# A change to a kernel

A Trainium2 kernel in raw Bass. Each change is traced through the code before it is run; then its result is given, and at the end why.

## The inputs

From the reference program:

~~~python
kernel_name = 'mk_xattn_ffn_d1_seqx_r4_7cbf67'
~~~

The reference program's inputs, by name, type and shape:

~~~text
x: float32 [32, 256, 256]
ctx_1024: float32 [32, 256, 256]
L0_xattn_Wq1: float32 [256, 512]
L0_xattn_Wk1: float32 [256, 512]
L0_xattn_Wv1: float32 [256, 512]
L0_xattn_Wq2: float32 [256, 512]
L0_xattn_Wk2: float32 [256, 512]
L0_xattn_Wv2: float32 [256, 512]
L0_xattn_alpha_attn: float32 []
L0_xattn_Wout: float32 [512, 256]
L0_xattn_bout: float32 [256]
L0_ffn_gate_w: float32 [16, 256]
L0_ffn_w1: float32 [16, 256, 128]
L0_ffn_w3: float32 [16, 256, 128]
L0_ffn_w2: float32 [16, 128, 256]
~~~

## The kernel

This version passes the check below. Parts that the changes do not touch are left out, as marked.

~~~python
import math
from contextlib import ExitStack
import concourse.bass as bass
from concourse import mybir
F32 = mybir.dt.float32
F32R = mybir.dt.float32r
U32 = mybir.dt.uint32
I32 = mybir.dt.int32
BF16 = mybir.dt.bfloat16
ALU = mybir.AluOpType
ACT = mybir.ActivationFunctionType
AX = mybir.AxisListType
P = 128
TOP_K = 4
EPS = 1e-5
HEAD_DIM = 64
# ... lines 17 to 19 left out
def flat(ap):
    names = " ".join("abcd"[:len(ap.shape) - 1])
    return ap.rearrange(f"p {names} -> p ({names})")
def spread(ap, axis, shape):
    return ap.unsqueeze(axis).to_broadcast(shape)
# ... lines 25 to 28 left out
def xattn_moe_kernel(nc, x, ctx, Wq1, Wk1, Wv1, Wq2, Wk2, Wv2, alpha_attn, Wout, bout,
                     gate_w, w1, w3, w2, out):
    B, S, D = x.shape
    INNER = Wq1.shape[1]
    E, _, I = w1.shape
    KT = D // P
    ST = S // P
    PAIRS = INNER // P
    STEPS = 2 * PAIRS
# ... lines 38 to 40 left out
    TOKENS = B * S
    TT = TOKENS // P
    GROUP = 2 * P
    REGION = TOKENS
    ROW = D + 4
    GROUPS = TOKENS * TOP_K // GROUP + E
    MOST = TOKENS // GROUP
# ... lines 48 to 54 stand in the diff
    assert math.frexp(SCALE)[0] == 0.5
    assert GROUPS % LOADS == 0 and GROUPS >= 3 * LOADS
    ROUTER_STEPS = 20
    x_rows = nc.dram_tensor("x_rows", [E * REGION + E * GROUP, ROW], F32, kind="Internal").ap()
    y_rows = nc.dram_tensor("y_rows", [DUMP + 2 * E * GROUP, D], F32, kind="Internal").ap()
    mid_rows = nc.dram_tensor("mid_rows", [TOKENS, D], F32, kind="Internal").ap()
    with ExitStack() as stack:
        def sb(name, shape, dt=F32, stack=stack):
            return stack.enter_context(nc.sbuf_tensor(name, shape, dt))
        def ps(name, shape, dt=F32, stack=stack):
            return stack.enter_context(nc.psum_tensor(name, shape, dt))
        def sem(name):
            return stack.enter_context(nc.semaphore(name))
# ... lines 68 to 72 left out
        ident = sb("ident", [P, P])
        before = sb("before", [P, P], BF16)
# ... lines 75 to 79 left out
        expert = sb("expert", [P, E])
        region = sb("region", [P, E])
        base = sb("base", [P, E])
        target = sb("target", [P, ST, TOP_K])
        table_row = sb("table_row", [1, 2, TC * P], I32)
        fills = sb("fills", [P, MOST])
        tri = sb("tri", [P, E, E])
# ... lines 87 to 92 stand in the diff
            qT = [[sb(f"qT{d}_{part}", [P, PAIRS, S], F32R, a) for part in ("hi", "lo")] for d in range(2)]
            kT = [[sb(f"kT{d}_{part}", [P, PAIRS, S], F32R, a) for part in ("hi", "lo")] for d in range(2)]
            val = [sb(f"val{d}", [P, ST, INNER], stack=a) for d in range(2)]
            rowsT = [[sb(f"rowsT{i}_{part}", [P, KT, S], F32R, a) for part in ("hi", "lo")] for i in range(2)]
# ... lines 97 to 101 left out
            x_mid = sb("x_mid", [P, ST, D], stack=a)
# ... lines 103 to 105 left out
            routed = sb("routed", [P, ST, TOP_K, ROW], stack=a)
# ... lines 107 to 133 left out
            full = small("full", [P, E])
# ... lines 135 to 140 left out
            table_f = small("table_f", [P, 2, FIRST])
        with ExitStack() as later:
            wgu_lo = sb("wgu_lo", [P, E, KT, 2, I], F32R, later)
# ... lines 144 to 154 stand in the diff
                past = plan("past", [P, E])
                pastn = plan("pastn", [P, E])
                tail = plan("tail", [P, E])
                usedn = plan("usedn", [P, E])
                texp = plan("texp", [P, 1])
                tstart = plan("tstart", [P, 1])
# ... lines 161 to 167 stand in the diff
            actT = [[sb(f"actT_hi{i}", [P, 2, P], F32R, later), sb(f"actT_lo{i}", [P, 2, P], F32R, later)]
                    for i in range(2)]
            y_out = [sb(f"y_out{i}", [P, 2, D], stack=later) for i in range(4)]
# ... lines 171 to 175 left out
        with ExitStack() as a:
            p_s = ps("p_s", [P, 4, 2 * S], stack=a)
            p_pt = ps("p_pt", [P, 2, 2 * S], stack=a)
            p_av = ps("p_av", [P, 2 * S], stack=a)
            p_x = ps("p_x", [P, 2 * S], stack=a)
        p_xt = ps("p_xt", [P, 2, 2, KT, P])
        p_gu = ps("p_gu", [P, 2, 2, 2 * I])
        p_at = ps("p_at", [P, 2, 512])
        p_y = ps("p_y", [P, 2, 2, D])
        sems = {}
        def new(*names):
            for n in names:
                sems[n] = sem(n)
            return [sems[n] for n in names] if len(names) > 1 else sems[names[0]]
        LATE_SLOTS = E // 2 + E // 4
        early_in = [sem(f"early_in{i}") for i in range(4)]
        middle_in = sem("middle_in")
        late_in = [sem(f"late_in{i}") for i in range(LATE_SLOTS)]
# ... lines 194 to 202 stand in the diff
        z_back = sem("z_back")
        out_stored = sem("out_stored")
        consts_set, al_set, early_hi, early_lo, middle_hi, late_lo, gate_t, gate_hi, gate_lo = new(
# ... lines 206 to 209 left out
        scores_done, nmx_set, exp_done, inv_set, normed_p = new(
# ... lines 211 to 213 left out
        stats_set, mv_set, ve_set, rstd_set, ln1_set, ln2_set, x_res_set = new(
            "stats_set", "mv_set", "ve_set", "rstd_set", "ln1_set", "ln2_set", "x_res_set")
        moe_t, moeT_hi, moeT_lo, logits_done, logits_read, router_step, router_exp, places_done, copies_set = new(
            "moe_t", "moeT_hi_set", "moeT_lo_set", "logits_done", "logits_read", "router_step", "router_exp",
            "places_done", "copies_set")
        plan_step = new("plan_step")
# ... lines 220 to 251 left out
        MIDDLE = len(middle)
        late = []
# ... lines 254 to 259 left out
        LATE = len(late)
        def arrived(pieces, slots, n):
            return 16 * sum(len(pieces[m][1]) for m in range(n % slots, n + 1, slots))
        def norm1(b):
            return 1 if isinstance(b, int) and b == 0 else 2 * b
        def norm2(b, cur):
            return 2 * b + 1 if cur else 2 * b
# ... lines 267 to 281 left out
        def stage_a(eng, body):
            body(-1, True, False, False, False)
            body(0, True, True, False, False)
            body(1, True, True, True, False)
            with eng.Fori(2, B - 1) as b:
                body(b, True, True, True, True)
            body(B - 1, False, True, True, True)
            body(B, False, False, True, True)
            body(B + 1, False, False, False, True)
        def stage_b(eng, body, before=0, after=3):
            for j in range(-before, LOADS):
                body(j, j % LOADS)
            with eng.Fori(1, GROUPS // LOADS - 1) as q:
                for r in range(LOADS):
                    body(LOADS * q + r, r)
            for j in range(GROUPS - LOADS, GROUPS + after):
                body(j, j % LOADS)
# ... lines 299 to 304 stand in the diff
            eng.dma_start(to[:, :, D:ROW].bitcast(I32), pad_target[:, n, :, :],
                          allow_slow_non_contiguous=True).then_inc(filled, 16)
        FILLED = 32 * E
        LAST_ROW = E * REGION + (E - 1) * GROUP
# ... lines 309 to 314 stand in the diff
            if isinstance(batches, int) and batches > B - 2:
                eng.wait_ge(last_sent, 16 * ST * TOP_K * (batches - (B - 2)))
        @block.sync
        def _(sp):
            sp.dma_start(rows[:, :, :], ctx_dram[0]).then_inc(ctx_landed, 16)
            sp.dma_start(gate_rows[:, :], gate_w).then_inc(const_in, 16)
            sp.dma_start(bias[:, :], bout.rearrange("(a n) -> a n", a=1).to_broadcast([P, D])).then_inc(const_in, 16)
            sp.dma_start(al[:, 0:1], alpha_attn.rearrange("(a n) -> a n", a=1).to_broadcast([P, 1])).then_inc(const_in, 16)
# ... lines 323 to 359 left out
            sp.wait_ge(proj_done, PROJS * B)
            for n in range(LATE):
                load_piece(late, n, late_in[n])
            rows_gone(sp, B - 2)
# ... lines 364 to 369 stand in the diff
            rows_gone(sp, B)
            sp.wait_ge(table_set, 1)
# ... lines 372 to 375 left out
            def next_group(q, r):
                wait_alone(sp, xg_t, LOADS * (q - 1) + r + 1)
                sp.wait_ge(y_sent[r % 4], 32 * (LOADS // 4 * (q - 1) + r // 4 + 1))
                load_group(LOADS * q + r, r)
# ... lines 380 to 385 stand in the diff
                    if LOADS * (q - 1) + r < Z_AHEAD:
                        load_z(LOADS * (q - 1) + r, z_back)
            with sp.Fori(3, GROUPS // LOADS) as q:
                for r in range(LOADS):
                    next_group(q, r)
            for i in range(4):
                sp.wait_ge(y_sent[i], 32 * (GROUPS // 4))
# ... lines 393 to 399 left out
        def _(pool):
# ... lines 401 to 404 left out
            pool.affine_select(out=ident[:, :], in_=ident[:, :], compare_op=ALU.not_equal, fill=1.0,
                               base=0, pattern=[[-1, P]], channel_multiplier=1).then_inc(consts_set, 1)
            pool.affine_select(out=before[:, :], in_=before[:, :], compare_op=ALU.is_gt, fill=0.0,
                               base=0, pattern=[[1, P]], channel_multiplier=-1).then_inc(consts_set, 1)
            pool.iota(pad_target[:, :, :, :], [[GROUP, 2 * E], [P, 2], [0, ROW - D]], base=DUMP, channel_multiplier=1).then_inc(consts_set, 1)
            pool.memset(mhalf[:, :], -0.5).then_inc(consts_set, 1)
            for t, pattern, start, mult in (
# ... lines 412 to 420 left out
                pool.iota(t, pattern, base=start, channel_multiplier=mult,
                          allow_small_or_imprecise_dtypes=True).then_inc(consts_set, 1)
            pool.wait_ge(const_in, 16 * N_CONST)
# ... lines 424 to 433 stand in the diff
                for h, t in [(h, t) for h in heads for t in range(ST)]:
                    g = 2 * h + t
                    pool.tensor_tensor(pr[:, h, t, :], pr[:, h, t, :], rc[:, g:g + 1].to_broadcast([P, S]),
# ... lines 437 to 455 stand in the diff
                if prev and not cur:
# ... lines 457 to 470 stand in the diff
                    normalise(b, 2)
                    normalise(b, 3)
# ... lines 473 to 487 left out
        def _(act):
# ... lines 489 to 520 left out
            def exps(b, u, tiles=range(4)):
                act.wait_ge(nmx_set, STEPS * b + u + 1)
                wait(act, pt_done, 2 * (STEPS * b + u - 1))
                wait(act, inv_set, STEPS * b + u - 1)
# ... lines 525 to 529 left out
            def iteration(b, nxt, cur, prev, old):
                pb = b - 1
# ... lines 532 to 538 stand in the diff
                    proj_evac(b, 1, flat(qT[0][0][:, 2:4, :]))
                    proj_evac(b, 3, flat(kT[1][0][:, 2:4, :]))
                    proj_evac(b, 8, flat(qT[1][0][:, 0:2, :]))
# ... lines 542 to 575 left out
                    exps(b, 4, (0, 1))
                if prev:
# ... lines 578 to 583 stand in the diff
                    middle_piece(b, 0, 5)
                if nxt:
                    proj_evac(b + 1, 2, flat(kT[1][0][:, 0:2, :]))
                    act.wait_ge(x_t, b + 2)
                    act.copy(flat(rowsT[1][0][:, :, :]), p_pt[:, 0, :]).then_inc(rowsT_hi, 1)
# ... lines 589 to 595 left out
                    middle_piece(b, 0, 8)
                if prev:
# ... lines 598 to 603 stand in the diff
                if cur:
                    probsT_out(b, 5)
                    exps(b, 7)
            def context_hi(b):
                act.wait_ge(ctx_t, b + 1)
# ... lines 609 to 619 stand in the diff
                    act.wait_ge(xg_t, j + 2)
                    wait(act, gu_done, j)
                    act.copy(flat(xgT[i][0][:, :, :, :]), flat(p_xt[:, i, :, :, :])).then_inc(xgT_hi, 1)
                if exists(j - 1):
                    i = (r + 1) % 2
                    act.wait_ge(gu_done, j)
                    wait(act, act_t, j - 2)
                    act.activation(gated[i][:, :, :], p_gu[:, i, :, 0:I], ACT.Tanh, scale=0.5).then_inc(tanh_done, 1)
                if exists(j - 3):
                    i = (r + 1) % 2
                    act.wait_ge(act_t, j - 2)
                    wait(act, down_done, j - 4)
                    act.copy(flat(actT[i][0][:, :, :]), p_at[:, i, 0:2 * P]).then_inc(actT_hi, 1)
                if exists(j - 5):
                    i, o = (r + 1) % 2, (r - 5) % 4
# ... lines 635 to 641 stand in the diff
            act.wait_ge(out_stored, 16 * B)
        @block.vector
        def _(dve):
            dve.wait_ge(al_set, 1)
            dve.tensor_scalar(alphas[:, 0:1], al[:, 1:2], 0.5, 0.5, ALU.mult, ALU.add).then_inc(al_set, 1)
            dve.tensor_scalar(alphas[:, 1:2], al[:, 1:2], -0.5, 0.5, ALU.mult, ALU.add).then_inc(al_set, 1)
# ... lines 648 to 655 left out
            def norm_stats(n, src):
                for t in range(ST):
                    last = dve.bn_stats(stats[:, t, :], src[:, t, :])
# ... lines 659 to 665 left out
            def norm_apply(n, src, dst, done):
                dve.wait_ge(rstd_set, n)
                for t in range(ST):
                    last = dve.tensor_scalar(dst(t), src[:, t, :], mv[:, t, 0:1], rstd[:, t:t + 1],
                                             ALU.subtract, ALU.mult)
                last.then_inc(done, 1)
            def late_pieces(first, end):
                for n in range(first, end):
                    dve.wait_ge(late_in[n], arrived(late, LATE_SLOTS, n))
                    slot, _, hi, lo = late[n]
                    dve.tensor_tensor(lo, slot, hi.bitcast(F32), ALU.subtract).then_inc(late_lo, 1)
# ... lines 677 to 714 left out
            def route(m):
# ... lines 716 to 718 left out
                dve.tensor_tensor(place[:, :, :], p_x[:, 64:64 + ST * E].rearrange("p (t e) -> p t e", t=ST),
                                  spread(base[:, :], 1, [P, ST, E]), ALU.add).then_inc(router_step, 1)
                dve.wait_ge(router_step, step + 14)
                dve.tensor_tensor(base[:, :], p_x[:, 96:96 + E], base[:, :], ALU.add).then_inc(router_step, 1)
                dve.tensor_tensor(onehot[:, :, :, :], onehot[:, :, :, :], spread(place[:, :, :], 2, TE),
                                  ALU.mult).then_inc(router_step, 1)
# ... lines 725 to 732 stand in the diff
            def row_max(b, u):
                dve.wait_ge(scores_done, STEPS * b + nth_scores(u))
                i = u % 2
                wait(dve, exp_done, 4 * (STEPS * b + u - 1))
                dve.tensor_reduce(nmx[i][:, :], p_s[:, 2 * i:2 * i + 2, :].rearrange("p h (t k) -> p (h t) k", t=ST),
                                  AX.X, ALU.max, negate=True).then_inc(nmx_set, 1)
            def normalise(b, u):
                i = u % 2
                dve.wait_ge(exp_done, 4 * (STEPS * b + u + 1))
                wait(dve, normed_p, 4 * (STEPS * b + u - 1))
                dve.reciprocal(inv[i][:, :], sums[i][:, :]).then_inc(inv_set, 1)
# ... lines 744 to 747 left out
            def early_rest(m):
                dve.wait_ge(early_hi, m + 1)
                slot, _, hi, lo, factor = early[m]
# ... lines 751 to 776 left out
            def first_rows():
# ... lines 778 to 786 left out
                dve.tensor_tensor(past_f[:, :, :], past_f[:, :, :], spread(full[:, :], 1, FE),
                                  ALU.mult).then_inc(first_step, 1)
                dve.tensor_tensor(used[:, :], used[:, :], full[:, :], ALU.min).then_inc(first_step, 1)
                dve.tensor_scalar(trow_f[:, :], table_f[:, 1, :], float(REGION), None, ALU.mult).then_inc(first_step, 1)
                dve.wait_ge(first_step, 13)
                dve.tensor_reduce(tstart_f[:, :], past_f[:, :, :], AX.X, ALU.add).then_inc(first_step, 1)
                dve.wait_ge(first_step, 14)
                dve.tensor_tensor(tstart_f[:, :], first_no[:, :], tstart_f[:, :], ALU.subtract).then_inc(first_step, 1)
# ... lines 795 to 807 stand in the diff
                    proj_rest(b, 7, half(kT[0], 1))
                if old:
# ... lines 810 to 816 left out
                if prev:
                    probsT_out(pb, STEPS - 2)
                if cur:
# ... lines 820 to 826 stand in the diff
                    normalise(b, 1)
                    proj_rest(b, 9, half(qT[1], 1))
                    row_max(b, 2)
                    probsT_out(b, 0)
                    row_max(b, 3)
# ... lines 832 to 838 stand in the diff
                    dve.tensor_tensor(flat(x_mid[:, :, :]), p_x[:, :], flat(x_res[:, :, :]),
# ... lines 840 to 849 stand in the diff
                if cur and not nxt:
                    first_counts()
# ... lines 852 to 863 left out
                if nxt:
                    dve.wait_ge(ctx_t, b + 2)
                    norm_apply(norm1(b + 1), x_in, lambda t: rows[:, t, :], ln1_set)
                if cur:
# ... lines 868 to 874 stand in the diff
                if cur:
                    row_max(b, 5)
                    normalise(b, 4)
                if nxt:
                    dve.wait_ge(rowsT_hi, 2 * b + 4)
                    dve.tensor_tensor(flat(rowsT[1][1][:, :, :]), p_pt[:, 0, :],
                                      flat(rowsT[1][0][:, :, :]).bitcast(F32), ALU.subtract).then_inc(rowsT_lo, 1)
# ... lines 882 to 888 stand in the diff
                    late_pieces(0, 1)
# ... lines 890 to 895 left out
                if prev:
                    router_top(pb)
                if nxt:
# ... lines 899 to 940 stand in the diff
                    dve.wait_ge(xgT_hi, j + 2)
                    dve.tensor_tensor(flat(xgT[i][1][:, :, :, :]), flat(p_xt[:, i, :, :, :]),
                                      flat(xgT[i][0][:, :, :, :]).bitcast(F32), ALU.subtract).then_inc(xgT_lo, 1)
                if exists(j - 1):
                    dve.wait_ge(tanh_done, j)
                    dve.scalar_tensor_tensor(gated[i][:, :, :], gated[i][:, :, :], 1.0, p_gu[:, i, :, 0:I],
                                             ALU.add, ALU.mult).then_inc(gate_step, 1)
                    dve.wait_ge(gate_step, j)
                    dve.tensor_tensor(gated[i][:, :, :], p_gu[:, i, :, I:2 * I], gated[i][:, :, :],
# ... lines 950 to 960 stand in the diff
                    dve.wait_ge(z_back, 16 * Z_AHEAD)
                for k in range(TOP_K):
                    for t in range(ST):
                        if k:
                            dve.wait_ge(z_step, ST * TOP_K * b + ST * k + t - 1)
                        dve.scalar_tensor_tensor(z[b][:, t, :], y_in[b % 4][:, t, k, :],
                                                 share[:, ST * b + t, k:k + 1], z[b][:, t, :],
                                                 ALU.mult, ALU.add).then_inc(z_step, 1)
        @block.tensor
        def _(pe):
            pe.wait_ge(consts_set, 17)
            pe.wait_ge(const_in, 16 * N_CONST)
            for k in range(KT):
                last = pe.transpose(p_x[:, k * E:(k + 1) * E], gate_rows[:, k * P:(k + 1) * P], ident[0:E, 0:E])
            last.then_inc(gate_t, 1)
            PASSES = ((0, 0), (0, 1), (1, 0))
            def transpose_rows(dst, src):
                for k in range(KT):
                    for t in range(ST):
                        mm = pe.transpose(dst[:, k * S + t * P:k * S + (t + 1) * P],
                                          src(t)[:, k * P:(k + 1) * P], ident[:, :])
                return mm
# ... lines 983 to 1063 left out
            def attend(b, u):
# ... lines 1065 to 1071 left out
                for k in range(ST):
                    for h in range(2):
                        r = HEAD_DIM * h
                        c = p * P + r
                        mm = pe.matmul(p_av[r:r + HEAD_DIM, 0:S], val[d][:, k, c:c + HEAD_DIM], probsT[u % 2][:, h, k, :],
# ... lines 1077 to 1079 left out
            def context_t(b):
# ... lines 1081 to 1085 left out
                transpose_rows(p_x, lambda t: rows[:, t, :]).then_inc(ctx_t, 1)
            def rows_t(b):
                pe.wait_ge(ln1_set, b + 1)
                wait(pe, pt_out_a, STEPS * (b - 1) + 4)
                transpose_rows(p_pt[:, 0, :], lambda t: rows[:, t, :]).then_inc(x_t, 1)
            def moe_rows_t(m, cur):
# ... lines 1092 to 1098 stand in the diff
                if part == 0 and old:
                    pe.wait_ge(router_step, ROUTER_STEPS * (b - 1) + 15)
                if isinstance(b, int) and b == 0:
                    pe.wait_ge(wout_in, 16)
                for t, c in OUT_PARTS[part]:
                    mm = pe.matmul(p_x[:, t * D:(t + 1) * D], attnT[:, c, t * P:(t + 1) * P], wout[:, c, :],
# ... lines 1105 to 1128 left out
            def iteration(b, nxt, cur, prev, old):
# ... lines 1130 to 1174 left out
                if cur:
# ... lines 1176 to 1178 left out
                    scores(b, 4)
                    scores(b, 5)
# ... lines 1181 to 1186 stand in the diff
                    project(b + 1, 2)
# ... lines 1188 to 1193 stand in the diff
                    else:
                        pe.wait_ge(attn_out, PAIRS * b + 1)
# ... lines 1196 to 1201 left out
                    if prev:
                        pe.wait_ge(router_step, ROUTER_STEPS * pb + 1)
                    probs_t(b, 4)
                if nxt:
                    project(b + 1, 6)
# ... lines 1207 to 1222 stand in the diff
                return pe.value_load(table_row[0:1, 1, bass.ds(j, 1)], min_val=0, max_val=E - 1)
            experts = {}
# ... lines 1225 to 1236 stand in the diff
                    pe.wait_ge(xg_in[(r + 2) % LOADS], xg_loads(j + 2, r + 2))
                    wait(pe, xgT_lo, j + 1)
                    for n in range(2):
                        for k in range(KT):
                            mm = pe.transpose(p_xt[:, i, n, k, :], xg[(r + 2) % LOADS][:, n, k * P:(k + 1) * P], ident[:, :])
                    mm.then_inc(xg_t, 1)
                if exists(j):
                    experts[r] = expert_of(j)
                    pe.wait_ge(xgT_lo, j + 1)
                    wait(pe, act_set, j - 1)
                    for n in range(2):
                        m = 0
                        for k in range(KT):
                            for h, a in PASSES:
                                mm = pe.matmul(p_gu[:, i, n, :], xgT[i][h][:, n, k, :],
                                               wgu[a][:, bass.ds(experts[r], 1), k, :, :].rearrange("p e g i -> p (e g i)"),
                                               start=(m == 0), stop=(m == 5))
                                m += 1
                    mm.then_inc(gu_done, 1)
# ... lines 1256 to 1261 stand in the diff
                if exists(j - 4):
                    pe.wait_ge(actT_lo, j - 3)
                    wait(pe, y_set, j - 5)
                    for n in range(2):
                        for m, (h, a) in enumerate(PASSES):
                            mm = pe.matmul(p_y[:, i, n, :], actT[i][h][:, n, :],
                                           wdn[a][:, bass.ds(experts[(r - 4) % LOADS], 1), :].rearrange("p e d -> p (e d)"),
                                           start=(m == 0), stop=(m == 2))
# ... lines 1270 to 1276 stand in the diff
def kernel(**inputs):
    import numpy as _np
# ... lines 1279 to 1292 left out
~~~

## The check

Each version is built for the chip and then run in the instruction-level simulator with its race detector on. The run must end, and the outputs must be finite and agree with the reference within bounds. A version can fail by a data race, a semaphore race, a deadlock, NaN or inf, wrong values, a read of memory that it has not written, or a refusal by the build. The simulator fills memory that was never written with NaN and refuses most reads of bytes that still belong to an earlier tile. The race detector takes semaphore waits and drains, with what follows from them, as order. Queue order serves between TensorE's matmuls and transposes, except in the row-tile case below; on another engine it does not order a compute instruction's write after an earlier compute instruction's read, whatever the distance. It also counts as data races, when nothing orders them, two engines on one PSUM bank and 32-partition quadrant, reads included; two matmuls from different row tiles of one tiling mode into one bank and quadrant; and two Pool instructions in which different Q7 cores both read or both write the same 16 partitions, the cores being counted from each operand's start partition. A wait on an engine's compute instruction covers its earlier compute instructions. Most reads of SBUF or PSUM bytes last written under another tensor's name are refused, padding included.

## Change 1, to the kernel above

~~~diff
--- before.py
+++ after.py
@@ -48,7 +48,7 @@
     DUMP = TOKENS * TOP_K
     PIECE = KT * INNER
     LOADS = 16
-    FIRST = LOADS // 2
+    FIRST = 3 * LOADS // 4
     Z_AHEAD = 24
     TC = -(-GROUPS // P)
     assert B > E + 2 and S == 2 * P and D == 2 * P and INNER == 4 * P and I == P and B >= 4 and B % 4 == 0
@@ -87,6 +87,8 @@
         group_no = sb("group_no", [P, 1])
         place_no = sb("place_no", [P, 1])
         used = sb("used", [P, E])
+        left = sb("left", [P, E])
+        counted = sb("counted", [P, E])
         first_row = sb("first_row", [1, 2, FIRST], I32)
         with ExitStack() as a:
             wp = [sb("wp_hi", [P, 6, KT, INNER], F32R, a), sb("wp_lo", [P, 6, KT, INNER], F32R, a)]
@@ -144,11 +146,13 @@
             wdn_lo = sb("wdn_lo", [P, E, D], F32R, later)
             wgu = [wgu_hi, wgu_lo]
             wdn = [wdn_hi, wdn_lo]
-            xg_more = [sb(f"xg{i}", [P, 2, ROW], stack=later) for i in range(LOADS // 2, LOADS)]
+            xg_more = sb("xg_more", [P, LOADS // 2, 2, ROW], stack=later)
+            assert LOADS - FIRST == 4 and ST * TOP_K == 8
+            routed_last = xg_more[:, FIRST - LOADS // 2:, :, :].rearrange("p (t a) b r -> p t (a b) r", t=ST)
             with ExitStack() as planning:
                 plan = lambda name, shape, dt=F32: sb(name, shape, dt, planning)
                 count = plan("count", [P, E])
-                over = plan("over", [P, E, MOST])
+                over = plan("over", [P, E, 3])
                 ngroups = plan("ngroups", [P, E])
                 trin = plan("trin", [P, E, E])
                 ends = plan("ends", [P, E])
@@ -161,7 +165,8 @@
                 table = plan("table", [P, 2, TC])
             z_first = [sb(f"z_ahead{i}", [P, ST, D], stack=later) for i in range(11)]
             sb("filler", [P, PAIRS * S * 8 + ST * INNER * 2 - LOADS // 2 * 2 * ROW - 11 * ST * D], stack=later)
-            xg = [sb(f"xg{i}", [P, 2, ROW], stack=later) for i in range(LOADS // 2)] + xg_more
+            xg = [sb(f"xg{i}", [P, 2, ROW], stack=later) for i in range(LOADS // 2)]
+            xg += [xg_more[:, i, :, :] for i in range(LOADS // 2)]
             xgT = [[sb(f"xgT_hi{i}", [P, 2, KT, P], F32R, later), sb(f"xgT_lo{i}", [P, 2, KT, P], F32R, later)]
                    for i in range(2)]
             gated = [sb(f"gated{i}", [P, 2, I], stack=later) for i in range(2)]
@@ -194,9 +199,10 @@
         wout_in = new("wout_in")
         const_in, x_landed, ctx_landed, mid_stored, rows_sent = new(
             "const_in", "x_landed", "ctx_landed", "mid_stored", "rows_sent")
-        pads_filled, table_t, table_set = new("pads_filled", "table_t", "table_set")
+        pads_filled, table_set = new("pads_filled", "table_set")
         last_sent, first_step, first_set = new("last_sent", "first_step", "first_set")
         spares_filled = new("spares_filled")
+        late_lo_down = new("late_lo_down")
         xg_in = [sem(f"xg_in{i}") for i in range(LOADS)]
         y_sent = [sem(f"y_sent{i}") for i in range(4)]
         y_back = [sem(f"y_back{i}") for i in range(4)]
@@ -299,6 +305,7 @@
         def exists(j):
             return not isinstance(j, int) or 0 <= j < GROUPS
         PLAN = 15
+        TABLE_AT = 5
         def fill_pad(eng, first, n, filled):
             to = x_rows[first:first + GROUP, :].rearrange("(n p) d -> p n d", p=P)
             eng.dma_start(to[:, :, 0:D], spread(bias[:, :], 1, [P, 2, D])).then_inc(filled, 16)
@@ -309,6 +316,8 @@
         def load_rows(eng, r, row):
             eng.dma_start(xg[r][:, :, 0:D + 1],
                           x_rows[bass.ds(row, GROUP), 0:D + 1].rearrange("(n p) d -> p n d", p=P)).then_inc(xg_in[r], 16)
+        def rows_to_send(m):
+            return routed_last if isinstance(m, int) and m == B - 1 else routed
         def rows_gone(eng, batches):
             wait(eng, rows_sent, 16 * ST * TOP_K * min(batches, B - 2) if isinstance(batches, int)
                  else 16 * ST * TOP_K * batches)
@@ -364,6 +373,8 @@
             sp.wait_ge(x_res_set, B)
             sp.wait_ge(first_set, 1)
             for r in range(FIRST):
+                if r == LOADS // 2:
+                    sp.wait_ge(scores_done, STEPS * B)
                 load_rows(sp, r, sp.value_load(first_row[0:1, 0, r:r + 1], min_val=0, max_val=LAST_ROW))
             iteration(B, False, True)
             sp.wait_ge(spares_filled, FILLED)
@@ -380,6 +391,7 @@
             def load_z(b, landed):
                 sp.dma_start(z[b][:, :, :], mid_dram[b]).then_inc(landed, 16)
             sp.wait_ge(mid_stored, 16 * B)
+            sp.wait_ge(table_set, 2)
             for q in (1, 2):
                 for r in range(LOADS):
                     next_group(q, r)
@@ -424,10 +436,10 @@
             def rsqrt(n):
                 pool.wait_ge(ve_set, n)
                 pool.tensor_tensor(rstd[:, :], ve[:, :], mhalf[:, :], ALU.pow).then_inc(rstd_set, 1)
-            def send(i, last):
+            def send(i, to_send, last):
                 t, k = i // TOP_K, i % TOP_K
                 pool.indirect_dma_start(x_rows, bass.IndirectOffsetOnAxis(ap=slot_i[:, t, k:k + 1], axis=0),
-                                        routed[:, t, k, :], None).then_inc(last_sent if last else rows_sent, 16)
+                                        to_send[:, t, k, :], None).then_inc(last_sent if last else rows_sent, 16)
             def normalise(b, u, heads=(0, 1)):
                 pool.wait_ge(inv_set, STEPS * b + u + 1)
                 pr, rc = probs[u % 2], inv[u % 2]
@@ -437,19 +449,24 @@
                                        ALU.mult).then_inc(normed_p, 1)
             def iteration(b, nxt, cur, prev, old):
                 last = isinstance(b, int) and b >= B
-                if prev:
-                    normalise(b - 1, STEPS - 1, (0,))
+                to_send = rows_to_send(b - 2)
+                if prev:
+                    normalise(b - 1, STEPS - 1, (0,) if cur else (0, 1))
+                if prev and not cur:
+                    pool.memset(routed_last[:, :, :, D + 1:ROW], 0.0).then_inc(consts_set, 1)
+                if last:
+                    pool.wait_ge(consts_set, 18)
                 if old:
                     pool.wait_ge(pads_filled, FILLED)
                     wait_alone(pool, router_step, ROUTER_STEPS * (b - 1))
                     wait_alone(pool, copies_set, b - 1)
                     for i in range(2):
-                        send(i, last)
-                if prev:
+                        send(i, to_send, last)
+                if prev and cur:
                     normalise(b - 1, STEPS - 1, (1,))
                 if old:
                     for i in range(2, 5):
-                        send(i, last)
+                        send(i, to_send, last)
                 if cur:
                     normalise(b, 0)
                     normalise(b, 1)
@@ -457,14 +474,20 @@
                     rsqrt(norm2(b, cur))
                 if old:
                     for i in range(5, 7):
-                        send(i, last)
+                        send(i, to_send, last)
                 if cur:
                     wait(pool, mid_set, b)
                     pool.wait_ge(x_landed, 16 * (b + 1))
                     pool.tensor_tensor(x_res[:, :, :], x_in[:, :, :], spread(bias[:, :], 1, [P, ST, D]),
                                        ALU.add).then_inc(x_res_set, 1)
                 if old:
-                    send(7, last)
+                    send(7, to_send, last)
+                if prev and not cur:
+                    pool.wait_ge(middle_hi, MIDDLE)
+                    for n in range(E // 2, E // 2 + 2):
+                        pool.wait_ge(late_in[n], arrived(late, LATE_SLOTS, n))
+                        slot, _, hi, lo = late[n]
+                        pool.tensor_tensor(lo, slot, hi.bitcast(F32), ALU.subtract).then_inc(late_lo_down, 1)
                 if prev and cur:
                     rsqrt(norm2(b, cur))
                 if cur:
@@ -532,7 +555,7 @@
                 if cur:
                     proj_evac(b, 0, flat(qT[0][0][:, 0:2, :]))
                     middle_piece(b, 1, 9)
-                if old:
+                if old and (prev or cur):
                     copies(b - 2, 0)
                     copies(b - 2, 1)
                 if cur:
@@ -578,6 +601,11 @@
                     act.wait_ge(moe_t, pb + 1)
                     wait(act, logits_done, pb)
                     act.copy(flat(moeT[0][:, :, :]), p_av[:, :]).then_inc(moeT_hi, 1)
+                if prev and not cur:
+                    act.wait_ge(mid_stored, 16 * B)
+                    group(-1, LOADS - 1)
+                    group(0, 0)
+                    copies(pb, 0)
                 if cur:
                     probsT_out(b, 3)
                     exps(b, 4, (2, 3))
@@ -598,6 +626,8 @@
                     act.wait_ge(logits_read, pb + 1)
                     wait(act, router_step, ROUTER_STEPS * pb)
                     act.activation(pexp[:, :, :], lexp[:, :, :], ACT.Exp).then_inc(router_exp, 1)
+                if prev and not cur:
+                    copies(pb, 1)
                 if nxt:
                     proj_evac(b + 1, 6, flat(kT[0][0][:, 0:2, :]))
                     proj_evac(b + 1, 7, flat(kT[0][0][:, 2:4, :]))
@@ -609,11 +639,10 @@
                 act.copy(flat(rowsT[0][0][:, :, :]), p_x[:, :]).then_inc(rowsT_hi, 1)
             def copies(m, t):
                 act.wait_ge(ln2_set, m + 1)
-                ins = act.copy(routed[:, t, 1:TOP_K, 0:D], spread(routed[:, t, 0, 0:D], 1, [P, TOP_K - 1, D]))
+                to_send = rows_to_send(m)
+                ins = act.copy(to_send[:, t, 1:TOP_K, 0:D], spread(to_send[:, t, 0, 0:D], 1, [P, TOP_K - 1, D]))
                 if t == ST - 1:
                     ins.then_inc(copies_set, 1)
-            stage_a(act, iteration)
-            act.wait_ge(mid_stored, 16 * B)
             def group(j, r):
                 if exists(j + 1):
                     i = (r + 1) % 2
@@ -635,7 +664,8 @@
                     act.wait_ge(down_done, j - 4)
                     wait(act, y_sent[o], 8 * (j - 5 - o))
                     act.copy(flat(y_out[o][:, :, :]), flat(p_y[:, i, :, :])).then_inc(y_set, 1)
-            stage_b(act, group, before=1, after=5)
+            stage_a(act, iteration)
+            stage_b(act, group, before=-1, after=5)
             for b in range(B):
                 act.wait_ge(z_step, ST * TOP_K * (b + 1))
                 act.dma_start(out_dram[b], z[b][:, :, :]).then_inc(out_stored, 16)
@@ -725,8 +755,10 @@
                 dve.wait_ge(router_step, step + 16)
                 dve.tensor_reduce(slotf[:, :, :], onehot[:, :, :, :], AX.X, ALU.add).then_inc(router_step, 1)
                 dve.wait_ge(router_step, step + 17)
+                if isinstance(m, int) and m == B - 1:
+                    rows_gone(dve, m)
                 dve.tensor_copy(slot_i[:, :, :], slotf[:, :, :]).then_inc(router_step, 1)
-                dve.tensor_copy(routed[:, :, :, D].bitcast(I32), target[:, :, :]).then_inc(router_step, 1)
+                dve.tensor_copy(rows_to_send(m)[:, :, :, D].bitcast(I32), target[:, :, :]).then_inc(router_step, 1)
                 dve.wait_ge(router_step, step + 19)
                 dve.tensor_scalar(target[:, :, :], target[:, :, :], float(S * TOP_K), None,
                                   ALU.add).then_inc(router_step, 1)
@@ -795,13 +827,18 @@
                 dve.wait_ge(first_step, 15)
                 dve.scalar_tensor_tensor(table_f[:, 0, :], tstart_f[:, :], float(GROUP), trow_f[:, :],
                                          ALU.mult, ALU.add).then_inc(first_step, 1)
-                dve.wait_ge(first_step, 16)
+                dve.tensor_tensor(left[:, :], full[:, :], used[:, :], ALU.subtract).then_inc(first_step, 1)
+                dve.scalar_tensor_tensor(counted[:, :], full[:, :], float(GROUP), region[:, :],
+                                         ALU.mult, ALU.add).then_inc(first_step, 1)
+                dve.wait_ge(first_step, 18)
                 dve.tensor_copy(first_row[:, :, :], table_f[0:1, :, :]).then_inc(first_set, 1)
             def iteration(b, nxt, cur, prev, old):
                 pb = b - 1
                 if old:
                     router_onehot(b - 2)
                     router_chosen(b - 2)
+                if old and not prev:
+                    group(0, 0)
                 if prev:
                     normalise(pb, STEPS - 1)
                 if cur:
@@ -820,7 +857,7 @@
                     row_max(b, 1)
                 if prev:
                     if not cur:
-                        late_pieces(1, 4)
+                        late_pieces(1, 2)
                     probsT_out(pb, STEPS - 1)
                 if cur:
                     normalise(b, 0)
@@ -832,7 +869,7 @@
                     normalise(b, 2)
                 if prev:
                     if not cur:
-                        late_pieces(4, 7)
+                        late_pieces(2, 6)
                     dve.wait_ge(outp_done, pb + 1)
                     dve.wait_ge(x_res_set, pb + 1)
                     wait(dve, mid_stored, 16 * pb)
@@ -840,10 +877,9 @@
                                       ALU.add).then_inc(mid_set, 1)
                     dve.wait_ge(mid_set, pb + 1)
                     norm_stats(norm2(b, cur), x_mid)
-                    if not cur:
-                        late_pieces(7, 8)
-                    rows_gone(dve, pb)
-                    norm_apply(norm2(b, cur), x_mid, lambda t: routed[:, t, 0, 0:D], ln2_set)
+                    if cur:
+                        rows_gone(dve, pb)
+                    norm_apply(norm2(b, cur), x_mid, lambda t: rows_to_send(pb)[:, t, 0, 0:D], ln2_set)
                 if cur:
                     probsT_out(b, 1)
                     normalise(b, 3)
@@ -868,7 +904,7 @@
                     probsT_out(b, 3)
                 if prev:
                     if not cur:
-                        late_pieces(8, 9)
+                        late_pieces(6, 7)
                     dve.wait_ge(moeT_hi, pb + 1)
                     dve.tensor_tensor(flat(moeT[1][:, :, :]), p_av[:, :],
                                       flat(moeT[0][:, :, :]).bitcast(F32), ALU.subtract).then_inc(moeT_lo, 1)
@@ -882,7 +918,8 @@
                     proj_rest(b + 1, 2, half(kT[1], 0))
                 if prev:
                     if not cur:
-                        late_pieces(9, 10)
+                        group(-1, LOADS - 1)
+                        late_pieces(7, 8)
                     read_logits(pb)
                 if cur and not nxt:
                     first_rows()
@@ -899,42 +936,42 @@
                     proj_rest(b + 1, 6, half(kT[0], 0))
                 if cur:
                     probsT_out(b, 5)
-            stage_a(dve, iteration)
             n_steps = [0]
             def planned(ins):
                 n_steps[0] += 1
                 ins.then_inc(plan_step, 1)
                 dve.wait_ge(plan_step, n_steps[0])
-            dve.wait_ge(router_step, ROUTER_STEPS * B)
-            planned(dve.scalar_tensor_tensor(count[:, :], base[:, :], float(1 - GROUP), region[:, :],
-                                             ALU.add, ALU.subtract))
-            planned(dve.tensor_tensor(over[:, :, :], spread(count[:, :], 2, [P, E, MOST]),
-                                      spread(fills[:, :], 1, [P, E, MOST]), ALU.is_gt))
-            dve.tensor_scalar(count[:, :], count[:, :], -1.0, 0.0, ALU.add, ALU.max)
-            planned(dve.tensor_reduce(ngroups[:, :], over[:, :, :], AX.X, ALU.add))
-            planned(dve.tensor_tensor(ngroups[:, :], ngroups[:, :], used[:, :], ALU.subtract))
-            planned(dve.tensor_tensor(trin[:, :, :], tri[:, :, :], spread(ngroups[:, :], 1, [P, E, E]), ALU.mult))
-            dve.tensor_tensor(count[:, :], count[:, :], region[:, :], ALU.add)
-            planned(dve.tensor_reduce(ends[:, :], trin[:, :, :], AX.X, ALU.add))
-            dve.tensor_scalar(tail[:, :], expert[:, :], place_no[:, 0:1], None, ALU.is_equal)
-            planned(dve.tensor_scalar(past[:, :], ends[:, :], group_no[:, 0:1], None, ALU.is_le))
-            planned(dve.tensor_reduce(texp[:, :], past[:, :], AX.X, ALU.add))
-            dve.tensor_tensor(tail[:, :], tail[:, :], count[:, :], ALU.mult)
-            dve.tensor_tensor(pastn[:, :], past[:, :], ngroups[:, :], ALU.mult)
-            planned(dve.tensor_scalar(usedn[:, :], expert[:, :], texp[:, 0:1], None, ALU.is_equal))
-            planned(dve.tensor_tensor(usedn[:, :], usedn[:, :], used[:, :], ALU.mult))
-            dve.tensor_tensor(pastn[:, :], usedn[:, :], pastn[:, :], ALU.subtract)
-            dve.tensor_copy(table[:, 1, 1:2], place_no[:, :])
-            planned(dve.tensor_scalar(table[:, 1, 0:1], texp[:, :], float(E - 1), None, ALU.min))
-            dve.tensor_reduce(table[:, 0, 1:2], tail[:, :], AX.X, ALU.add)
-            planned(dve.tensor_reduce(tstart[:, :], pastn[:, :], AX.X, ALU.add))
-            planned(dve.tensor_tensor(tstart[:, :], tstart[:, :], group_no[:, :], ALU.add))
-            dve.tensor_scalar(texp[:, :], texp[:, :], float(REGION), None, ALU.mult)
-            planned(dve.tensor_scalar(tstart[:, :], tstart[:, :], float(GROUP), None, ALU.mult))
-            planned(dve.tensor_tensor(table[:, 0, 0:1], tstart[:, :], texp[:, :], ALU.add))
-            assert n_steps[0] == PLAN
-            dve.wait_ge(table_t, 1)
-            dve.tensor_copy(flat(table_row[:, :, :]), p_x[0:1, 0:2 * TC * P]).then_inc(table_set, 1)
+            def plan_counts():
+                dve.wait_ge(router_step, ROUTER_STEPS * B)
+                planned(dve.scalar_tensor_tensor(count[:, :], base[:, :], float(1 - GROUP), counted[:, :],
+                                                 ALU.add, ALU.subtract))
+                planned(dve.tensor_tensor(over[:, :, :], spread(count[:, :], 2, [P, E, 3]),
+                                          spread(fills[:, 0:3], 1, [P, E, 3]), ALU.is_gt))
+                dve.tensor_scalar(tail[:, :], expert[:, :], place_no[:, 0:1], None, ALU.is_equal)
+                planned(dve.tensor_reduce(ngroups[:, :], over[:, :, :], AX.X, ALU.add))
+                planned(dve.tensor_tensor(ngroups[:, :], ngroups[:, :], left[:, :], ALU.add))
+            def plan_ends():
+                planned(dve.tensor_tensor(trin[:, :, :], tri[:, :, :], spread(ngroups[:, :], 1, [P, E, E]), ALU.mult))
+                dve.scalar_tensor_tensor(count[:, :], base[:, :], float(-GROUP), region[:, :], ALU.add, ALU.max)
+                planned(dve.tensor_reduce(ends[:, :], trin[:, :, :], AX.X, ALU.add))
+            def plan_experts():
+                planned(dve.tensor_scalar(past[:, :], ends[:, :], group_no[:, 0:1], None, ALU.is_le))
+                dve.tensor_tensor(tail[:, :], tail[:, :], count[:, :], ALU.mult)
+                planned(dve.tensor_reduce(texp[:, :], past[:, :], AX.X, ALU.add))
+                dve.tensor_tensor(pastn[:, :], past[:, :], ngroups[:, :], ALU.mult)
+                dve.tensor_copy(table[:, 1, 1:2], place_no[:, :])
+                planned(dve.tensor_scalar(usedn[:, :], expert[:, :], texp[:, 0:1], None, ALU.is_equal))
+                planned(dve.tensor_tensor(usedn[:, :], usedn[:, :], used[:, :], ALU.mult))
+                dve.tensor_reduce(table[:, 0, 1:2], tail[:, :], AX.X, ALU.add)
+                planned(dve.tensor_tensor(pastn[:, :], usedn[:, :], pastn[:, :], ALU.subtract))
+            def plan_rows():
+                planned(dve.tensor_reduce(tstart[:, :], pastn[:, :], AX.X, ALU.add))
+                dve.tensor_scalar(table[:, 1, 0:1], texp[:, :], float(E - 1), None, ALU.min)
+                planned(dve.tensor_tensor(tstart[:, :], tstart[:, :], group_no[:, :], ALU.add))
+                dve.tensor_scalar(texp[:, :], texp[:, :], float(REGION), None, ALU.mult)
+                planned(dve.tensor_scalar(tstart[:, :], tstart[:, :], float(GROUP), None, ALU.mult))
+                planned(dve.tensor_tensor(table[:, 0, 0:1], tstart[:, :], texp[:, :], ALU.add))
+                assert n_steps[0] == PLAN
             def group(j, r):
                 i = (r + 1) % 2
                 if exists(j + 1):
@@ -950,11 +987,23 @@
                                       ALU.mult).then_inc(act_set, 1)
                 if exists(j - 3):
                     dve.wait_ge(actT_hi, j - 2)
+                    if isinstance(j, int) and j in (TABLE_AT + 1, TABLE_AT + 2):
+                        v = j - TABLE_AT - 1
+                        dve.tensor_copy(table_row[:, v, :], p_at[0:1, i, 2 * P:2 * P + TC * P]).then_inc(table_set, 1)
                     dve.tensor_tensor(flat(actT[i][1][:, :, :]), p_at[:, i, 0:2 * P],
                                       flat(actT[i][0][:, :, :]).bitcast(F32), ALU.subtract).then_inc(actT_lo, 1)
-                if isinstance(j, int) and j in (-1, 0):
-                    late_pieces(LATE - 1 + j, LATE + j)
-            stage_b(dve, group, before=1, after=3)
+                if isinstance(j, int) and j == 1:
+                    late_pieces(LATE - 2, LATE - 1)
+                    plan_counts()
+                elif isinstance(j, int) and j == 2:
+                    late_pieces(LATE - 1, LATE)
+                    plan_ends()
+                elif isinstance(j, int) and j == 3:
+                    plan_experts()
+                elif isinstance(j, int) and j == 4:
+                    plan_rows()
+            stage_a(dve, iteration)
+            stage_b(dve, group, before=-1, after=3)
             for b in range(B):
                 dve.wait_ge(y_back[b % 4], 16 * (b // 4 + 1 + max(0, (b - Z_AHEAD) // 4 + 1)))
                 if b == 0:
@@ -1092,7 +1141,7 @@
                 pe.wait_ge(ln2_set, m + 1)
                 if cur:
                     pe.wait_ge(attn_out, PAIRS * (m + 1) + 1)
-                transpose_rows(p_av, lambda t: routed[:, t, 0, 0:D]).then_inc(moe_t, 1)
+                transpose_rows(p_av, lambda t: rows_to_send(m)[:, t, 0, 0:D]).then_inc(moe_t, 1)
             OUT_PARTS = ([(0, 0), (0, 1), (0, 2)], [(0, 3), (1, 0), (1, 1), (1, 2), (1, 3)])
             def out_project(b, part, old=True):
                 pe.wait_ge(attn_out, PAIRS * (b + 1) - 1 + part)
@@ -1181,6 +1230,9 @@
                     probs_half(b, 2, 1)
                 if prev:
                     moe_rows_t(pb, cur)
+                if prev and not cur:
+                    group(-2, LOADS - 2)
+                    group(-1, LOADS - 1)
                 if cur:
                     probs_t(b, 3)
                 if nxt:
@@ -1188,6 +1240,8 @@
                     rows_t(b + 1)
                 if prev:
                     logits(pb, cur)
+                if prev and not cur:
+                    group(0, 0)
                 if cur:
                     if prev:
                         pe.wait_ge(moeT_lo, b)
@@ -1207,16 +1261,6 @@
                     project(b + 1, 7)
                 if cur:
                     probs_t(b, 5)
-            stage_a(pe, iteration)
-            def transpose_table():
-                pe.wait_ge(plan_step, PLAN)
-                for v in range(2):
-                    for c in range(TC):
-                        mm = pe.transpose(p_x[0:1, (v * TC + c) * P:(v * TC + c + 1) * P], table[:, v, c:c + 1],
-                                          ident[:, :])
-                mm.then_inc(table_t, 1)
-            pe.wait_ge(middle_hi, MIDDLE)
-            pe.wait_ge(first_set, 1)
             def expert_of(j):
                 if isinstance(j, int) and j < FIRST:
                     return pe.value_load(first_row[0:1, 1, j:j + 1], min_val=0, max_val=E - 1)
@@ -1225,12 +1269,14 @@
             def group(j, r):
                 i = r % 2
                 if isinstance(j, int) and j == 0:
-                    transpose_table()
+                    pe.wait_ge(middle_hi, MIDDLE)
+                    pe.wait_ge(first_set, 1)
+                    pe.wait_ge(late_lo, E // 2)
+                elif isinstance(j, int) and j == 4:
                     pe.wait_ge(late_lo, LATE - 2)
-                elif isinstance(j, int) and j == 4:
-                    pe.wait_ge(late_lo, LATE)
+                    pe.wait_ge(late_lo_down, 2)
                 elif isinstance(j, int) and j == FIRST:
-                    pe.wait_ge(table_set, 1)
+                    pe.wait_ge(table_set, 2)
                 if exists(j - 4) and r < 4:
                     experts[(r - 4) % LOADS] = expert_of(j - 4)
                 if exists(j + 2):
@@ -1256,6 +1302,11 @@
                 if exists(j - 2):
                     pe.wait_ge(act_set, j - 1)
                     wait(pe, actT_lo, j - 3)
+                    if isinstance(j, int) and j in (TABLE_AT, TABLE_AT + 1):
+                        v = j - TABLE_AT
+                        pe.wait_ge(plan_step, PLAN)
+                        for c in range(TC):
+                            pe.transpose(p_at[0:1, i, (2 + c) * P:(3 + c) * P], table[:, v, c:c + 1], ident[:, :])
                     for n in range(2):
                         mm = pe.transpose(p_at[:, i, n * P:(n + 1) * P], gated[i][:, n, :], ident[:, :])
                     mm.then_inc(act_t, 1)
@@ -1270,7 +1321,8 @@
                     mm.then_inc(down_done, 1)
             def xg_loads(j, r):
                 return 16 // LOADS * (j - r % LOADS) + 16
-            stage_b(pe, group, before=2, after=4)
+            stage_a(pe, iteration)
+            stage_b(pe, group, before=-1, after=4)
 _INS = ['x', 'ctx_1024', 'L0_xattn_Wq1', 'L0_xattn_Wk1', 'L0_xattn_Wv1', 'L0_xattn_Wq2', 'L0_xattn_Wk2',
         'L0_xattn_Wv2', 'L0_xattn_alpha_attn', 'L0_xattn_Wout', 'L0_xattn_bout', 'L0_ffn_gate_w', 'L0_ffn_w1',
         'L0_ffn_w3', 'L0_ffn_w2']
~~~

### Trace

1. The hunks in order.
   - FIRST goes 8 → 12. Permanent `left` and `counted` [P,16] appear. `xg_more` becomes one tensor, `routed_last` views its last four slots, and `over` shrinks to 3.
   - `xg` is rebuilt from the slices of `xg_more`. Semaphore `table_t` goes and `late_lo_down` comes.
   - TABLE_AT = 5 and `rows_to_send` are added.
   - SP waits for `scores_done` before slot 8, and for `table_set` 2 before the z loads.
   - Pool sends from `to_send`, clears the pad columns (`consts_set` 18), and makes late pieces 8 and 9.
   - ACT runs groups -1 and 0 and the last copies inside iteration B.
   - DVE gains a `rows_gone` in `route`, moves late pieces, groups and plan, and adds two first steps.
   - PE runs groups -2, -1 and 0 in iteration B, and transposes the table into `p_at`.

2. Constants. `late_in[n]` is indexed up to LATE-1, and the old late calls end at 10 plus two, so LATE = 12 and E = 16. ROW = 260. GROUPS is a multiple of LOADS = 16, and LOADS - FIRST = 4, as asserted.

3. Does `routed_last` have the right form? `xg_more[:, 4:, :, :]` is [P,4,2,260]. Splitting t=2 gives a=2, and (a b)=4=TOP_K. The view is contiguous and keeps the tensor's name, so a later load or send meets no foreign name.

4. What does it lie over? wp_hi and wp_lo are 24576 bytes each, the same 48 KiB as wgu_lo (32 KiB) plus wdn_lo (16 KiB). The filler formula balances xg_more, z_first and filler against qT, kT and val. Slots 8-11 are the first 8320 bytes of that range and slots 12-15 the next 8320: qT[1] and 256 bytes of kT[0].
   - SP waits `scores_done, STEPS * B` before slot 8, so PE has finished reading q and k.
   - The Pool memset follows `normalise(B-1, 7)`, which waits `inv_set`. That follows `exp_done`, `nmx_set` and the last `scores_done`.
   - Both are ordered.

5. Are all bytes of a `routed_last` row written before the send? `norm_apply` writes k=0 columns 0..255, ACT copies k=1..3, and DVE writes column 256 for all k. Pool writes D+1:ROW and waits `consts_set, 18`: PE's 17 plus this one. Pool then waits `router_step` 20B and `copies_set` B for iteration B+1. ACT makes copies_set B in iteration B with `copies(pb, 1)`, and `old and (prev or cur)` prevents a second increment in B+1. Complete.

6. Are `slot_i` and `routed` safe without `rows_gone(dve, B-1)` in the norm? The norm now writes the other buffer. `route(B-1)` calls `rows_gone(dve, B-1)`, which waits last_sent ≥ 16·8·1 = 128 before writing slot_i. The eight sends of batch B-2 are the first to use last_sent. Those of B-1 cannot start before router_step 20B, so no other increment can meet the wait. Slots 12-15 are loaded only after `rows_gone(sp, B)`, 256, which ends every read of `routed_last`.

7. Could SP's new wait on scores hang? Scores of B-1 need x_mid work up to B-2. DVE there waits `mid_stored, 16 * pb` with pb=B-2. The store of B-1 comes later, in SP's `iteration(B, False, True)`, and no score waits on it. No cycle shows.

8. Iteration B across the engines.
   - PE group(-2) transposes slot 0 into p_xt bank 0, and group(-1) slot 1 into bank 1. The old readers of p_s there are ACT and DVE. PE has waited ln2_set B, which follows DVE's exp_done wait, so both are done.
   - ACT group(-1) waits xg_t 1 and gives xgT_hi 1. ACT group(0) waits xg_t 2, which PE gives before `logits`.
   - DVE computes moeT_lo, then group(-1) (xgT_lo 1), then late piece 7 (late_lo 8), then `read_logits`.
   - PE does logits after group(-1) and then group(0), waiting late_lo 8 and xgT_lo 1. All are supplied.
   - ACT's `mid_stored, 16 * B` needs SP's store after mid_set B, which DVE sets before ln2. No cycle.

9. Does early xgT land on a live stage-A tensor such as moeT? The tensors declared on lines 97 to 105 and the small ones are partly left out, so the overlay of xgT cannot be formed. x_mid is covered by the mid_stored wait. `routed` already had its last sends in flight beside the old first groups. What else lies under xgT stays open.

10. Late pieces. DVE makes 0, 1, 2-5, 6, 7, then 10 after group 1 and 11 after group 2: ten in all. Pool makes 8 and 9 on `late_lo_down`. PE waits 8 at j=0, then 10 and 2 at j=4, where wdn is first used. Pool waits `middle_hi` for hi and `late_in` for the data, and SP issued those loads after proj_done. DVE group(2) needs PE only to group 1, so j=4 cannot hang. The slot addresses are left out.

11. Plan arithmetic. first_step gains two: 16 → 18, matching the wait. `left` = full - used. The new count subtracts 256·full as well, so three comparisons must cover the rest. A remainder of at most 255 plus 256 per uncounted batch gives at most 1023 rows even for three batches, hence three full groups. The tail max(base-256, region) equals the old max(n-256, 0)+region.

12. Plan steps: 4+2+5+4 = 15 = PLAN. Unmarked writes: `tail` is covered by the ngroups step, `count` by ends, `tail*count` by texp, and `pastn` by usedn. `table[:, 1, 0:1]` reads texp, and the waited tstart add stands before texp is scaled. The Trainium skill's Vector engine page says DRAIN does not make a same-engine read-after-write safe; here each has a semaphore.

13. Table through p_at. PE j=5 writes bank half i=1, columns 256-511, row 0. DVE at j=6 has i=1, waits actT_hi 4 (after act_t 4) and copies. PE j=6 and DVE j=7 use i=0.
    - PE's next write to half 1, at j=7, waits actT_lo 4, incremented after the copy.
    - ACT's read of the bank precedes actT_hi, so ACT and DVE never share it, as the Trainium skill's PSUM page requires.
    - Nothing accumulates in p_at, so cleared bits do no harm.
    - plan_step 15 comes after DVE group(4), which needs PE only to group 3.

14. Users of the table. SP needs row 0 only (table_set 1), and DVE's write of row 1 is disjoint. PE group(10) wants slot 12, after DVE group(6). PE at j=12 waits 2. z loads over the plan tensors wait table_set 2, which follows PE's read of table. p_y bank 6 is first written at j=4 and bank 7 at j=5, after late_lo 10 from DVE, which follows DVE's last p_x reads.

15. Python order: `stage_a` is now called after `group`, `expert_of` and `xg_loads` exist. `before=-1` starts stage B at 1, so on ACT, DVE and PE no group is missed or doubled.

16. No fault follows from the printed lines. The riskiest new access is the reuse of slots 12-15 as send rows, closed by the inv_set chain before the memset and by `rows_gone(sp, B)` before the loads. What stays open is the unseen layout under xgT while logits still run, which would show as a data race. The forecast is a pass.

Verdict before the run: it passes the check (chance of passing: 75 in 100).

### Result

The version passed the check.

## Why change 1 passed

A near version failed with a data race:

~~~text
RaceCondition: Single-core race (core 0)
WRITE(z_ahead0) without proper synchronization with prior op READ(table) which is PE instruction #11186, but this WRITE is only synchronized with PE instructions through #11168. The current op is SDMA packets on HWDGE queue of SP (qSPDynamicHW) engines 0,1,2,3,4,5,6,7,8,9,10,11,12,13,14,15 (#227 on engine 0).
Prior Instruction I-7874 :  PE Matmult out=[dt.float32@p_at_set+384:[[1024, 1], [1, 128]]] in=[dt.float32@ident_set:[[128, 128], [1, 128]], dt.float32@table_set+3:[[4, 128], [1, 1]]] start_tensor_calc=True stop_tensor_calc=True is_transpose=True tile_size=(128, 32) tile_position=(0, 0) 
[cut]
~~~

From that version to this one:

~~~diff
--- before.py
+++ after.py
@@ -392,4 +392,5 @@
                 sp.dma_start(z[b][:, :, :], mid_dram[b]).then_inc(landed, 16)
             sp.wait_ge(mid_stored, 16 * B)
+            sp.wait_ge(table_set, 2)
             for q in (1, 2):
                 for r in range(LOADS):
~~~

The easiest place to break was the reuse of the planning memory. `z_ahead0` lies over `table`, and this change makes PE read `table` in two trips: `v` = 0 at group 5 and `v` = 1 at group 6. DVE copies the rows at groups 6 and 7, so `table_set` reaches 1 after only the first row.

The line that keeps it right is `sp.wait_ge(table_set, 2)` before the `load_z` loop. DVE's second copy waits for `actT_hi` 5. ACT gives that after `act_t` 5, which the last transpose of PE's group 6 increments, behind the `table` transposes.

The near version lacks only that line. SP had passed `table_set` 1, and the first `next_group` adds `xg_t` 1 and `y_sent[0]` 32, which reach PE's group 4 at most. The message names WRITE(z_ahead0) against PE's READ(table). Its operands `table_set+3` and `p_at_set+384` are `table[:, 1, 1:2]` written to half 0: `v` = 1, `c` = 1, group 6. In the kernel before the change, both rows were transposed before `table_t`, and one copy followed, so `table_set` 1 covered every read.

The rule, from the check and the message: a DMA write over bytes that PE reads needs a wait that covers the last such read.

On a chip. No chip run of this version is shown, and a pass in the simulator leaves that open.

The trace in hindsight. The forecast was right. Step 14 decided the risk that the near version exposes: "z loads over the plan tensors wait table_set 2, which follows PE's read of table". Steps 12 and 13 supply its counts: 4+2+5+4 = 15 plan steps, and copies at groups 6 and 7. Step 16 ranked the send rows in slots 12-15 above this access; both are closed by printed lines. Steps 9 and 10 rested on left-out tensors and slot addresses. The pass settles for the simulator the doubt about what lies under `xgT`, and the slot addresses. Step 11 did not have the lines that compute `full` and `fills`; the pass supports its bound of three groups for the inputs run only.

To carry over. When a change splits one transfer out of a temporary into two, each with its own increment, recount every wait that guarded reuse of the temporary's memory: a wait for 1 that once covered all its reads now covers only the first part.
